# A change to a kernel

A Trainium2 kernel in raw Bass. Each change is traced through the code before it is run; then its result is given, and at the end why.

## The inputs

From the reference program:

~~~python
kernel_name = 'mk_vit_tower_d1_tok_img1024_r4_2910c6'
~~~

The reference program's inputs, by name, type and shape:

~~~text
x: float32 [32, 512, 256, 4]
L0_tok_weight: float32 [256, 4]
L0_tok_weighted_sum: float32 [256, 256]
L0_attn_Wq: float32 [256, 256]
L0_attn_bq: float32 [256]
L0_attn_Wk: float32 [256, 256]
L0_attn_bk: float32 [256]
L0_attn_Wv: float32 [256, 256]
L0_attn_bv: float32 [256]
L0_attn_Wo: float32 [256, 256]
L0_attn_bo: float32 [256]
L0_attn_Wpk: float32 [256, 256]
L0_attn_bpk: float32 [256]
L0_attn_Wpq: float32 [256, 256]
L0_attn_bpq: float32 [256]
L0_attn_rel_emb: float32 [128, 256]
L0_attn_ln_g: float32 [256]
L0_attn_ln_b: float32 [256]
L0_ffn_router_w: float32 [256, 8]
L0_ffn_router_b: float32 [8]
L0_ffn_w1: float32 [8, 256, 1024]
L0_ffn_b1: float32 [8, 1024]
L0_ffn_w2: float32 [8, 1024, 256]
L0_ffn_b2: float32 [8, 256]
~~~

## The kernel

This version passes the check below. Parts that the changes do not touch are left out, as marked.

~~~python
from contextlib import ExitStack
import numpy as np
import concourse.bass as bass
from concourse import mybir
F32 = mybir.dt.float32
BF16 = mybir.dt.bfloat16
I32 = mybir.dt.int32
U32 = mybir.dt.uint32
ALU = mybir.AluOpType
ACT = mybir.ActivationFunctionType
AX = mybir.AxisListType
P = 128
S = 512
H = 256
ND = 4
NH = 16
HD = H // NH
QT = S // P
HC = H // P
SPAN = 64
NP = 2 * SPAN
DFF = 1024
NE = 8
TOPK = 512
FC = DFF // P
CT = TOPK // P
EPS = 1e-5
# ... lines 28 to 39 stand in the diff
ST = SLOTS * HD
PLAIN = 3
# ... lines 42 to 49 stand in the diff
NG = NH // GH
NS = NH // SH
VROW = HD + 1
CROW = 32
XG = H + NE
BITS = 30
def after(eng, sem, count):
    if not isinstance(count, int) or count > 0:
        eng.wait_ge(sem, count)
def settled(eng, sem, count, passed):
    after(eng, sem, count)
    if not isinstance(count, int):
        eng.sem_inc(passed, 1)
def peeled(eng, steps, body):
    body(0, steps == 1)
    if steps > 2:
        with eng.Fori(1, steps - 1, 1) as i:
# ... lines 67 to 69 left out
def build(nc, io, B):
    T = B * S
    NT = T // P
    with ExitStack() as top:
        def sem(name):
            return top.enter_context(nc.semaphore(name))
        def dram(name, shape, dt=F32):
            return nc.dram_tensor(name, shape, dt).ap()
        passed = sem("passed")
# ... lines 79 to 84 left out
        d_skew = dram("d_skew", (RING, P, PITCH))
# ... lines 86 to 90 left out
        with ExitStack() as ctx:
            project(nc, io, B, ctx, sem, passed, d_tab, d_plain, d_stack, d_kterm, d_v, d_h)
        with ExitStack() as ctx:
            attend(nc, io, B, ctx, sem, passed, d_tab, d_plain, d_stack, d_kterm, d_v, d_skew, d_ctx)
        with ExitStack() as ctx:
            scores = ctx.enter_context(nc.sbuf_tensor("scores", [P, NE, NT], F32))
            with ExitStack() as inner:
                output(nc, io, B, inner, sem, passed, scores, d_h, d_ctx, d_share, d_xg)
# ... lines 99 to 101 left out
            w_in = [sem(f"e_w_in{u}") for u in range(2)]
# ... lines 103 to 106 left out
            with ExitStack() as inner:
                choose(nc, io, NT, inner, sem, passed, scores, chosen, d_scores, d_floor, load_expert)
            with ExitStack() as inner:
                experts(nc, io, T, inner, sem, passed, chosen, d_xg, w1, w2, b2, w_in, load_expert)
def project(nc, io, B, ctx, sem, passed, d_tab, d_plain, d_stack, d_kterm, d_v, d_h):
    def sb(name, shape, dt=F32):
        return ctx.enter_context(nc.sbuf_tensor("p_" + name, shape, dt))
    def ps(name, shape):
        return ctx.enter_context(nc.psum_tensor("p_ps_" + name, shape, F32))
    mix = sb("mix", [P, ND * HC, H])
    ident = sb("ident", [P, P])
# ... lines 118 to 125 left out
    x_in = [sem(f"p_x_in{u}") for u in range(2)]
    with ExitStack() as tctx:
        def tsb(name, shape, dt=F32):
            return tctx.enter_context(nc.sbuf_tensor("t_" + name, shape, dt))
        def tps(name, shape):
            return tctx.enter_context(nc.psum_tensor("t_ps_" + name, shape, F32))
# ... lines 132 to 138 left out
        ends = tsb("ends", [P, 2])
# ... lines 140 to 149 left out
        t_turn = tps("turn", [P, S])
# ... lines 151 to 153 left out
        t_low = tps("low", [2 * NH, 2 * TW])
        t_in, t_const, t_dve, t_pe, t_pool, t_out = (
            sem("t_" + n) for n in ("in", "const", "dve", "pe", "pool", "out"))
# ... lines 157 to 172 left out
        with nc.Block() as block:
# ... lines 174 to 248 left out
            def _(pe):
# ... lines 250 to 260 left out
                for w in range(2):
                    for c in range(HC):
                        of = pos[:, w, c * P:(c + 1) * P]
# ... lines 264 to 291 left out
    m_t = ps("m_t", [2 * NH, S])
# ... lines 293 to 304 left out
    with nc.Block() as block:
# ... lines 306 to 334 left out
        def _(pe):
# ... lines 336 to 345 left out
            def turn(n):
                after(pe, xn_done, n + 1)
                after(pe, turnA, n)
                after(pe, turnD, n)
                for c in range(HC):
                    for t in range(QT):
                        mm = pe.transpose(m_turn[:, c, t * P:(t + 1) * P], xn[:, t, c * P:(c + 1) * P], ident[:])
                    mm.then_inc(turn_done, 1)
# ... lines 354 to 369 left out
            def project_v(n):
                for half in range(2):
                    after(pe, v_kept, 2 * n + half)
                    for t in range(2):
                        at = (2 * half + t) * P
# ... lines 375 to 397 left out
        def _(act):
            def keep_h(n, i, u, half):
# ... lines 400 to 403 left out
                nc.scalar.activation(h_sb[:, u, 2 * half:2 * half + 2], m_h[:, 2 * half:2 * half + 2],
                                     ACT.Identity).then_inc(h_kept, 1)
            def keep_turned(n):
                after(act, turn_done, HC * n + 1)
                nc.scalar.activation(xnT[:, 0], m_turn[:, 0], ACT.Identity).then_inc(turnA, 1)
            def keep_qk(n, i, u, m):
# ... lines 410 to 417 left out
                if m < HC:
                    nc.scalar.activation(full_q[:, c], src, ACT.Identity, bias=qk_bias[:, 0, c:c + 1])
                    ins = nc.scalar.activation(part_q[:, u, 0, c], src, ACT.Identity,
                                               bias=qk_bias[:, 0, c:c + 1])
                else:
                    for out in (full_k[:, c], part_k[:, u, 0, c]):
                        nc.scalar.activation(out[:, 0:S], src, ACT.Identity, bias=qk_bias[:, 2, c:c + 1])
                        ins = nc.scalar.activation(out[:, S:], src[:, 0:KW - S], ACT.Identity,
                                                   bias=qk_bias[:, 3, c:c + 1])
                ins.then_inc(qk_kept, 1)
            def keep_terms(n):
# ... lines 429 to 432 left out
                nc.scalar.activation(part_t[:, 0], m_t[:], ACT.Identity, bias=kterm_bias[:]).then_inc(t_kept, 1)
# ... lines 434 to 451 left out
        def _(pool):
# ... lines 453 to 456 left out
            def lower(n, u, m):
                c = m % HC
                after(pool, qk_kept, CH * n + m + 1)
                after(pool, parts_done, (CH + 1) * (n - 1) + m + 1 if not isinstance(n, int) or n else 0)
                left, full, part = ((rest_q[:, c], full_q[:, c], part_q[:, u, 0, c]) if m < HC else
                                    (rest_k[:, c], full_k[:, c], part_k[:, u, 0, c]))
                nc.gpsimd.tensor_tensor(left, full, part, ALU.subtract).then_inc(low_done, 1)
            def batch(n, u, more):
# ... lines 465 to 469 left out
                nc.gpsimd.tensor_tensor(full_t[:], full_t[:], part_t[:, 0], ALU.subtract).then_inc(low_done, 1)
# ... lines 471 to 476 left out
        def _(dve):
# ... lines 478 to 494 left out
            def keep_turned(n):
                after(dve, turn_done, HC * n + 2)
                nc.vector.tensor_copy(xnT[:, 1], m_turn[:, 1]).then_inc(turnD, 1)
            def keep_v(n, half):
# ... lines 499 to 501 left out
                nc.vector.tensor_tensor(
# ... lines 503 to 505 left out
                    ALU.add).then_inc(v_kept, 1)
            def split(n, u, m):
                c = m % HC
                after(dve, low_done, (CH + 1) * n + m + 1)
                if m < HC:
                    a, mid, low = rest_q[:, c], part_q[:, u, 1, c], part_q[:, u, 2, c]
                elif m < CH:
                    a, mid, low = rest_k[:, c], part_k[:, u, 1, c], part_k[:, u, 2, c]
                else:
                    a, mid, low = full_t[:], part_t[:, 1], part_t[:, 2]
                nc.vector.tensor_copy(mid, a).then_inc(mid_done, 1)
                after(dve, mid_done, (CH + 1) * n + m + 1)
                nc.vector.tensor_tensor(low, a, mid, ALU.subtract).then_inc(parts_done, 1)
            def batch(n, u, more):
# ... lines 520 to 531 left out
                keep_v(n, 1)
                split(n, u, 3)
                split(n, u, CH)
            dve.wait_ge(v_const, 1)
            moments_of(0, 0, 0)
            moments_of(0, 0, 1)
            spread_of(0)
            norm(0, 0)
            def body(i, last):
                batch(2 * i, 0, True)
                batch(2 * i + 1, 1, not last)
            peeled(dve, pairs, body)
# ... lines 544 to 562 stand in the diff
    m_tab = ps("m_tab", [P, 2, 2, TW])
# ... lines 564 to 588 stand in the diff
    def early(b, hh, lag):
        return isinstance(b, int) and b == 0 and hh < lag
    with nc.Block() as block:
# ... lines 592 to 598 stand in the diff
                    sp.dma_start(tabs[j * HD:(j + 1) * HD, w],
                                 d_tab[w, part].rearrange("(h d) x -> d h x", d=HD)).then_inc(const_in, 16)
            sp.wait_ge(zeroed_p, 2)
            sp.dma_start(tabs[ST + 3:, 1], d_plain).then_inc(const_in, 16)
            def load_stack(b, g):
                u = g % SR
                for j in range(SLOTS):
                    sp.dma_start(stack[j * HD:(j + 1) * HD, u],
                                 d_stack[b, j, g * SH * HD:(g + 1) * SH * HD].rearrange("(h d) x -> d h x", d=HD)
                                 ).then_inc(stack_in[u], 16)
                sp.dma_start(stack[ST:ST + 3, u, :, S:], d_kterm[b, :, g * SH:(g + 1) * SH]
                             ).then_inc(stack_in[u], 16)
            def load_values(b, half):
                sp.dma_start(values[:, half],
# ... lines 613 to 651 stand in the diff
                for hh in range(NH):
                    n = NH * b + hh
                    if not (last and hh + NEXT >= NH):
                        m = hh + NEXT
                        read_tables(n + NEXT, b + m // NH, m % NH)
                    if hh % SH == 0:
                        g = hh // SH + SR - 1
                        if not (last and g >= NS):
# ... lines 660 to 666 stand in the diff
                    if hh == NH // 2 + TURN + GH and not last:
                        settled(sp, pv_done, n - TURN - GH, passed)
                        load_values(b + 1, 0)
                    if hh % GH == (KEPT + 1) % GH and not early(b, hh, KEPT):
                        store_ctx(b, (hh - KEPT) // GH)
            peeled(sp, B, body)
            for g in (NG - 2, NG - 1):
                store_ctx(B - 1, g)
# ... lines 675 to 716 stand in the diff
            def tables(n, b, hh, part):
# ... lines 718 to 724 stand in the diff
                    mm = pe.matmul(m_tab[:, w, k], stack[0:rows, g % SR, hh % SH, at:at + P], tabs[0:rows, w, hh],
                                   start=True, stop=True)
                mm.then_inc(tab_done, 1)
            def scores(n, hh, t):
                if t == 0:
                    after(pe, filled, 2 * (n + 1))
                after(pe, s_kept, QT * n + t - 1)
                bank = m_s[:, t % 2]
                row = stack[0:ST + 3, hh // SH % SR, hh % SH]
                q = row[:, t * P:(t + 1) * P]
                far = max(0, t - 1) * P
                if far:
                    pe.matmul(bank[:, 0:far], q, row[:, 2 * S:2 * S + far], start=True, stop=False,
                              skip_group_check=True)
                pe.matmul(bank[:, far:], q, row[:, S + far:2 * S], start=not far, stop=False,
# ... lines 740 to 754 stand in the diff
                half = g // (NG // 2)
                if k == 0:
# ... lines 757 to 768 stand in the diff
                    tables(m, 0, m, part)
# ... lines 770 to 784 stand in the diff
            peeled(pe, B, body)
            for lag in range(TURN, 0, -1):
                context(HEADS - 2 * GH, B - 1, NG - 2, GH - lag)
                for k in range(QT):
                    turn(HEADS - lag, NH - lag, k)
            for k in range(QT):
# ... lines 791 to 841 stand in the diff
        def _(dve):
            nc.vector.memset(tabs[ST:, 1], 0.0).then_inc(zeroed_p, 1)
# ... lines 844 to 903 stand in the diff
    def ps(name, shape):
        return ctx.enter_context(nc.psum_tensor("o_ps_" + name, shape, F32))
    ident, wo = sb("ident", [P, P]), sb("wo", [P, HC, H])
    bo_row, wr, br_row = sb("bo_row", [P, H]), sb("wr", [P, HC, NE]), sb("br_row", [P, NE])
    minus_half = sb("minus_half", [P, QT])
    h_in, h_new = sb("h_in", [P, 2, QT, H]), sb("h_new", [P, 2, QT, H])
    c_in, shares = sb("c_in", [P, 2, HC, S]), sb("shares", [P, 2, HC, S])
    ctxn = sb("ctxn", [P, 2, HC, S])
    stats, moments = sb("stats", [P, QT, 6]), sb("moments", [P, QT, 2])
    var_eps, rstd = sb("var_eps", [P, QT]), sb("rstd", [P, QT])
    xg, xT = sb("xg", [P, 2, QT, XG]), sb("xT", [P, HC, S])
    logits, expd = sb("logits", [P, QT, NE]), sb("expd", [P, QT, NE])
    top_of, total, share = sb("top_of", [P, QT]), sb("total", [P, QT]), sb("share", [P, QT])
    m_o, m_turn, m_r = ps("m_o", [P, 2, QT, H]), ps("m_turn", [P, HC, S]), ps("m_r", [P, QT, NE])
# ... lines 918 to 921 left out
    const_in, half_set = sem("o_const_in"), sem("o_half_set")
    sums_in, inverted = sem("o_sums_in"), sem("o_inverted")
    sums_out = [sem(f"o_sums_out{u}") for u in range(2)]
    batch_in = [sem(f"o_batch_in{u}") for u in range(2)]
    h_stored = [sem(f"o_h_stored{u}") for u in range(2)]
    xg_stored = [sem(f"o_xg_stored{u}") for u in range(2)]
    (scaled, o_done, h_added, h_done, st_done, mo_done, ve_done, rs_done, xn_done, turn_done,
     turned, r_done, soft, exp_done, xg_done) = (sem("o_" + n) for n in (
# ... lines 930 to 938 left out
    with nc.Block() as block:
        @block.sync
        def _(sp):
            first = d_ctx[0, 0, HD]
# ... lines 943 to 945 left out
            for dst, src in consts:
                sp.dma_start(dst, src).then_inc(const_in, 16)
            def load_inputs(n, u):
                sp.dma_start(h_in[:, u], d_h[n].rearrange("(t p) o -> p t o", p=P)).then_inc(batch_in[u], 16)
                for c in range(HC):
                    at = d_ctx[n, c * (NG // HC)]
# ... lines 952 to 954 left out
            def load_shares(n, u):
                for c in range(HC):
                    of = d_share[n, c * (NH // HC)]
# ... lines 958 to 992 left out
        def _(pool):
            nc.gpsimd.memset(minus_half[:], -0.5).then_inc(half_set, 1)
            pool.wait_ge(half_set, 1)
            pool.wait_ge(const_in, 16 * len(consts))
            def scale_context(n, i, u):
                after(pool, batch_in[u], 16 * LOADS * (i + 1))
                after(pool, o_done, n - 1)
                nc.gpsimd.tensor_tensor(ctxn[:, u], c_in[:, u], shares[:, u], ALU.mult).then_inc(scaled, 1)
            def add_bias(n, u):
                nc.gpsimd.tensor_tensor(h_in[:, u], h_in[:, u], bo_row[:].unsqueeze(1).to_broadcast([P, QT, H]),
                                        ALU.add).then_inc(h_added, 1)
# ... lines 1004 to 1021 left out
        def _(pe):
# ... lines 1023 to 1030 left out
            def turn(n, u):
                after(pe, xn_done, n + 1)
                after(pe, turned, HC * n)
                for c in range(HC):
                    for t in range(QT):
                        mm = pe.transpose(m_turn[:, c, t * P:(t + 1) * P], xg[:, u, t, c * P:(c + 1) * P],
                                          ident[:])
                    mm.then_inc(turn_done, 1)
# ... lines 1039 to 1046 left out
            pe.wait_ge(const_in, 16 * len(consts))
# ... lines 1048 to 1058 left out
        def _(act):
            def body(i, last):
                for u in range(2):
                    n = 2 * i + u
                    for c in range(HC):
                        after(act, turn_done, HC * n + c + 1)
                        after(act, r_done, n)
                        nc.scalar.activation(xT[:, c], m_turn[:, c], ACT.Identity).then_inc(turned, 1)
# ... lines 1067 to 1122 left out
def choose(nc, io, NT, ctx, sem, passed, scores, chosen, d_scores, d_floor, load_expert):
    def sb(name, shape, dt=F32):
        return ctx.enter_context(nc.sbuf_tensor("c_" + name, shape, dt))
    def ps(name, shape):
        return ctx.enter_context(nc.psum_tensor("c_ps_" + name, shape, F32))
    ET = NE * NT
    before = sb("before", [P, P], BF16)
# ... lines 1130 to 1148 left out
    low, high = sb("low", [P, NE, NT], BF16), sb("high", [P, NE, NT], BF16)
# ... lines 1150 to 1161 left out
    ROUND = 5
    START = 4
    with nc.Block() as block:
# ... lines 1165 to 1203 left out
        def _(dve):
# ... lines 1205 to 1242 left out
            def ranks():
                below = m_below[:].rearrange("p g x -> p (g x)")
                every = m_all[:].rearrange("p g x -> p (g x)")
                flat = lambda x: x[:].rearrange("p e t -> p (e t)")
# ... lines 1247 to 1265 left out
            for e in range(NE):
# ... lines 1267 to 1269 left out
                of = lambda digits, n: digits[:, e].unsqueeze(1).to_broadcast([P, n, NT])
# ... lines 1271 to 1285 left out
def experts(nc, io, T, ctx, sem, passed, chosen, d_xg, w1, w2, b2, w_in, load_expert):
    def sb(name, shape, dt=F32):
        return ctx.enter_context(nc.sbuf_tensor("e_" + name, shape, dt))
    def ps(name, shape):
        return ctx.enter_context(nc.psum_tensor("e_ps_" + name, shape, F32))
    ident = sb("ident", [P, P])
# ... lines 1292 to 1297 left out
    const_in = sem("e_const_in")
    rows_in = [sem(f"e_rows_in{u}") for u in range(2)]
    (picked, gated, turn_done, turnA, turnD, one_done, one_kept, two_done, two_kept, ready, added) = (
        sem("e_" + n) for n in ("picked", "gated", "turn_done", "turnA", "turnD", "one_done", "one_kept",
# ... lines 1302 to 1304 left out
    with nc.Block() as block:
        @block.sync
        def _(sp):
            sp.dma_start(ident[:], io["ident"]).then_inc(const_in, 16)
            sp.dma_start(b1[:], io["b1T"]).then_inc(const_in, 16)
# ... lines 1310 to 1316 left out
        def _(pool):
# ... lines 1318 to 1324 left out
            def add_to_out(e, u):
                for c in range(CT):
                    settled(pool, ready, CT * e + c + 1, passed)
                    nc.gpsimd.indirect_dma_start(
                        out=out_rows, out_offset=bass.IndirectOffsetOnAxis(ap=index[:, u, c:c + 1], axis=0),
                        in_=result[:, u, c], in_offset=None, compute_op=ALU.add).then_inc(added, 16)
# ... lines 1331 to 1340 left out
        def _(pe):
            pe.wait_ge(const_in, 32)
            def turn(e, i, u):
                after(pe, rows_in[u], 16 * CT * (i + 1))
                after(pe, turnA, e)
                after(pe, turnD, e)
                for c in range(HC):
                    for t in range(CT):
                        mm = pe.transpose(m_turn[:, c, t * P:(t + 1) * P], rows[:, u, t, c * P:(c + 1) * P],
                                          ident[:])
                    mm.then_inc(turn_done, 1)
# ... lines 1352 to 1375 left out
        def _(act):
            act.wait_ge(const_in, 32)
            def keep_turned(e):
                after(act, turn_done, HC * e + 1)
                nc.scalar.activation(rowsT[:, 0], m_turn[:, 0], ACT.Identity).then_inc(turnA, 1)
            keep_turned(0)
            def body(i, last):
                for u in range(2):
                    e = 2 * i + u
                    after(act, two_done, CT * e)
                    for f in range(FC):
                        after(act, one_done, FC * e + f + 1)
                        nc.scalar.activation(hidden[:, f], m_1[:, f % 2], ACT.Relu,
                                             bias=b1[:, e, f:f + 1]).then_inc(one_kept, 1)
# ... lines 1390 to 1395 left out
        def _(dve):
# ... lines 1397 to 1400 left out
            def keep_turned(e, u):
                after(dve, turn_done, HC * e + 2)
                nc.vector.tensor_copy(rowsT[:, 1], m_turn[:, 1]).then_inc(turnD, 1)
                nc.vector.tensor_copy(gate[:, u], rows[:, u, :, H + e]).then_inc(gated, 1)
            def body(i, last):
                for u in range(2):
# ... lines 1407 to 1411 left out
                    for t in range(CT):
# ... lines 1413 to 1416 left out
                        nc.vector.tensor_scalar(result[:, u, t], result[:, u, t], gate[:, u, t:t + 1], None,
                                                ALU.mult).then_inc(ready, 1)
# ... lines 1419 to 1424 left out
def distances():
# ... lines 1426 to 1428 left out
    far = np.ceil(np.log(np.maximum(a, 1) / mid) / np.log((reach - 1) / mid) * (mid - 1) - 1e-6) + mid
    bucket = np.where(a <= mid, d, far * np.sign(d)).astype(np.int64)
    return np.clip(bucket + SPAN, 0, NP - 1)
def shape_constants(B):
    row = distances()
    low, high = row[0], row[-1]
    assert (row[:S - TLOW] == low).all() and (row[S - 2 + TLOW:] == high).all()
    pick = np.zeros((P, 2, TW), np.float32)
    for x in range(TW):
        d = x - TLOW
        for w, of in ((0, -d), (1, d)):
            pick[row[of + S - 1], w, x] += 1
            pick[low, w, x] -= 1
    ends = np.zeros((P, 2), np.float32)
    ends[low, 0] = ends[high, 1] = 1
    p = np.arange(P)
    own = np.zeros((P, HC, NH), np.float32)
    for c in range(HC):
        own[p, c, (c * P + p) // HD] = 1
# ... lines 1448 to 1454 stand in the diff
            "place": np.ascontiguousarray(place)}
def kernel(**inputs):
    import concourse.bacc as bacc
    from concourse.bass_utils import run_bass_kernel_spmd
    g = {k.replace("L0_", "").replace("attn_", "").replace("ffn_", ""): np.asarray(v) for k, v in inputs.items()}
    B = g["x"].shape[0]
    turn = np.ascontiguousarray
    arrays = {
        "xT": turn(g["x"].transpose(0, 3, 2, 1)),
        "tok_weight": turn(g["tok_weight"].T), "wsT": turn(g["tok_weighted_sum"].T),
        "bq_col": turn(g["bq"].reshape(HC, P).T), "bk_col": turn(g["bk"].reshape(HC, P).T),
        "b1T": turn(g["b1"].reshape(NE, FC, P).transpose(2, 0, 1)),
        **{k: turn(g[k]) for k in ("Wq", "Wk", "Wv", "Wo", "Wpk", "Wpq", "bv", "bo", "bpk", "bpq", "rel_emb",
# ... lines 1468 to 1471 left out
    io = {k: nc.dram_tensor("in_" + k, a.shape, mybir.dt.from_np(a.dtype), kind="ExternalInput").ap()
# ... lines 1473 to 1477 left out
~~~

## The check

Each version is built for the chip and then run in the instruction-level simulator with its race detector on. The run must end, and the outputs must be finite and agree with the reference within bounds. A version can fail by a data race, a semaphore race, a deadlock, NaN or inf, wrong values, a read of memory that it has not written, or a refusal by the build. The simulator fills memory that was never written with NaN and refuses most reads of bytes that still belong to an earlier tile. The race detector takes semaphore waits and drains, with what follows from them, as order. Queue order serves between TensorE's matmuls and transposes, except in the row-tile case below; on another engine it does not order a compute instruction's write after an earlier compute instruction's read, whatever the distance. It also counts as data races, when nothing orders them, two engines on one PSUM bank and 32-partition quadrant, reads included; two matmuls from different row tiles of one tiling mode into one bank and quadrant; and two Pool instructions in which different Q7 cores both read or both write the same 16 partitions, the cores being counted from each operand's start partition. A wait on an engine's compute instruction covers its earlier compute instructions. Most reads of SBUF or PSUM bytes last written under another tensor's name are refused, padding included.

## Change 1, to the kernel above

~~~diff
--- before.py
+++ after.py
@@ -28,12 +28,9 @@
 SCALE = float(1.0 / np.sqrt(np.float32(HD * 3)))
 TLOW = P
 TW = 2 * TLOW
-NEAR = 3 * P
-PAIR = 2 * NEAR + P
-PITCH = 4 * PAIR
+ROW = QT * TW + P
+PITCH = 2 * ROW
 AHEAD = 4
-BLOCKS = 11
-START_OF = (0, 2, 6, 9)
 SLOTS = 6
 SIDE_A = (0, 0, 1, 0, 2, 1)
 SIDE_B = (0, 1, 0, 2, 0, 1)
@@ -42,8 +39,9 @@
 KW = S + S // 2
 SW = S + KW
 RING = 4
-LEAD = 4
-NEXT = 2
+LEAD = 5
+NEXT = 3
+SCORED = 4
 SH = 2
 SR = 4
 GH = 4
@@ -544,19 +542,19 @@
 def attend(nc, io, B, ctx, sem, passed, d_tab, d_plain, d_stack, d_kterm, d_v, d_skew, d_ctx):
     def sb(name, shape, dt=F32):
         return ctx.enter_context(nc.sbuf_tensor("a_" + name, shape, dt))
-    def ps(name, shape):
-        return ctx.enter_context(nc.psum_tensor("a_ps_" + name, shape, F32))
+    def ps(name, shape, dt=F32):
+        return ctx.enter_context(nc.psum_tensor("a_ps_" + name, shape, dt))
+    SLOT, ORIGIN, RAW, BACK = 28, 2 + 7, (0, 12), 2 + AHEAD * 28
+    RIGHT, LEFT, OTHER, HOLES = (1, 11, 9), (-7, -1, 5), -5, (-6, 20)
     ident = sb("ident", [P, P])
-    past = sb("past", [P, 2, P])
+    past = sb("past", [P, 2, P], I32)
     tabs = sb("tabs", [ST + 3 + PLAIN, 2, NH, TW], BF16)
     stack = sb("stack", [ST + 3 + PLAIN, SR, SH, SW], BF16)
     skew_in = sb("skew_in", [P, 2, 2, QT, TW])
-    bias = sb("bias", [P, 2 + AHEAD * 2 * BLOCKS + 2, P])
-    beyond = sb("beyond", [P, 2, 2 * (QT - 1), P])
-    scored = sb("scored", [P, 2, QT, S])
+    bias = sb("bias", [P, BACK + 2, P])
+    high = sb("high", [P, AHEAD, 2, QT - 1])
+    scored = sb("scored", [P, SCORED, QT, S])
     top_of = sb("top_of", [P, 2, QT])
-    shift = sb("shift", [P, 2, QT])
-    probs = sb("probs", [P, 2, QT, S])
     probsT = sb("probsT", [P, GH, QT, S])
     values = sb("values", [P, 2, QT, NH // 2, VROW])
     ctx_sb = sb("ctx_sb", [P, 2, S])
@@ -564,25 +562,28 @@
     m_s = ps("m_s", [P, 2, S])
     m_t = ps("m_t", [P, 2, S])
     m_ctx = ps("m_ctx", [P, S])
-    const_in, zeroed, zeroed_p, zero_out = (sem("a_" + n) for n in ("const_in", "zeroed", "zeroed_p", "zero_out"))
+    m_past = ps("m_past", [P, 2, P], I32)
+    const_in, past_in, zeroed, zeroed_p, past_kept = (
+        sem("a_" + n) for n in ("const_in", "past_in", "zeroed", "zeroed_p", "past_kept"))
     stack_in = [sem(f"a_stack_in{u}") for u in range(SR)]
     values_in = [sem(f"a_values_in{u}") for u in range(2)]
     skew_out = [sem(f"a_skew_out{u}") for u in range(2)]
     bias_in = [sem(f"a_bias_in{u}") for u in range(AHEAD)]
-    (tab_done, tab_c, tab_p, beyond_done, filled, s_done, s_kept, shifted, exp_done, turn_done, turnA, turnD,
+    (tab_done, tab_kept, high_kept, parted, filled, s_done, s_kept, lowered, turn_done, turned,
      pv_done, ctx_kept, ctx_out) = (sem("a_" + n) for n in (
-         "tab_done", "tab_c", "tab_p", "beyond_done", "filled", "s_done", "s_kept", "shifted", "exp_done",
-         "turn_done", "turnA", "turnD", "pv_done", "ctx_kept", "ctx_out"))
+         "tab_done", "tab_kept", "high_kept", "parted", "filled", "s_done", "s_kept", "lowered",
+         "turn_done", "turned", "pv_done", "ctx_kept", "ctx_out"))
     STACKS = SLOTS + 1
     HEADS = B * NH
+    PARTS = 5
     TURN = 2
     KEPT = TURN + 2 * GH - 1
     scratch = d_skew.tensor
     flat = bias[:]
     def blocks(first, *dims):
         return bass.AP(flat.tensor, flat.offset + first * P, [list(flat.ap[0]), *([a * P, c] for a, c in dims), [1, P]])
-    def block_of(hh, w, t, k):
-        return 2 + (hh % AHEAD * 2 + w) * BLOCKS + START_OF[t] + k - max(0, t - 1)
+    def origin(hh):
+        return ORIGIN + hh % AHEAD * SLOT
     def turned_at(g, j, k):
         a, c = (k, j) if g % 2 else (j, k)
         return probsT[:, a, c]
@@ -592,7 +593,7 @@
         @block.sync
         def _(sp):
             sp.dma_start(ident[:], io["ident"]).then_inc(const_in, 16)
-            sp.dma_start(past[:], io["past"]).then_inc(const_in, 16)
+            sp.dma_start(past[:], io["past"]).then_inc(past_in, 16)
             for w in range(2):
                 for j in range(SLOTS):
                     part = (SIDE_B if w == 0 else SIDE_A)[j]
@@ -613,39 +614,30 @@
                              d_v[b].rearrange("(t p) x -> p t x", p=P)[
                                  :, :, half * NH // 2 * VROW:(half + 1) * NH // 2 * VROW]
                              .rearrange("p t (h r) -> p t h r", r=VROW)).then_inc(values_in[half], 16)
-            def write_tables(n, hh):
-                u, slot = hh % 2, hh % RING
-                for kept in (tab_c, tab_p):
-                    settled(sp, kept, 2 * (n + 1), passed)
-                for t in range(2):
-                    sp.dma_start(bass.AP(scratch, slot * P * PITCH + t * NEAR, [[PITCH + 1, P], [PAIR, 4], [1, TW]]),
-                                 skew_in[:, u].rearrange("p w (a t) x -> p (w a) t x", a=2)[:, :, t]
-                                 ).then_inc(skew_out[u], 16)
+            def write_tables(n, hh, par):
+                u, slot = par % 2, par % RING
+                settled(sp, tab_kept, 4 * (n + 1), passed)
+                sp.dma_start(bass.AP(scratch, slot * P * PITCH, [[PITCH + 1, P], [ROW, 2], [1, QT * TW]]),
+                             skew_in[:, u].rearrange("p w t x -> p w (t x)")).then_inc(skew_out[u], 16)
             def read_tables(n, b, hh):
                 u, v, slot = hh % 2, hh % AHEAD, hh % RING
-                settled(sp, skew_out[u], 32 * (NH // 2 * b + hh // 2 + 1), passed)
+                settled(sp, skew_out[u], 16 * (NH // 2 * b + hh // 2 + 1), passed)
                 settled(sp, s_kept, QT * (n - AHEAD + 1), passed)
-                sp.dma_start(flat[:, block_of(hh, 0, 0, 0):block_of(hh, 0, 0, 0) + 2 * BLOCKS].rearrange(
-                    "p (w c) x -> p w (c x)", w=2),
-                    bass.AP(scratch, slot * P * PITCH + P, [[PITCH, P], [2 * PAIR, 2], [1, BLOCKS * P]])
-                ).then_inc(bias_in[v], 16)
+                raw = bass.AP(flat.tensor, flat.offset + origin(hh) * P,
+                              [list(flat.ap[0]), [(RAW[1] - RAW[0]) * P, 2], [1, 7 * P]])
+                sp.dma_start(raw, bass.AP(scratch, slot * P * PITCH + P, [[PITCH, P], [ROW, 2], [1, 7 * P]])
+                             ).then_inc(bias_in[v], 16)
             def store_ctx(b, g):
                 settled(sp, ctx_kept, NG * b + g + 1, passed)
                 to = d_ctx[b, g] if g >= 0 else d_ctx[b - 1, NG + g]
                 sp.dma_start(to, ctx_sb[:, g % 2]).then_inc(ctx_out, 16)
             sp.wait_ge(zeroed_p, 4)
-            load_stack(0, 0)
-            sp.wait_ge(zeroed, 1)
-            for slot in range(RING):
-                sp.dma_start(d_skew[slot], scored[:].rearrange("p u t x -> p (u t x)")[:, 0:PITCH]
-                             ).then_inc(zero_out, 16)
-            for g in range(1, SR - 1):
+            for g in range(SR - 1):
                 load_stack(0, g)
             load_values(0, 0)
             load_values(0, 1)
-            sp.wait_ge(zero_out, 16 * RING)
             for m in range(LEAD):
-                write_tables(m, m)
+                write_tables(m, m, m)
                 if m >= LEAD - NEXT:
                     read_tables(m - LEAD + NEXT, 0, m - LEAD + NEXT)
             def body(b, last):
@@ -660,7 +652,7 @@
                             settled(sp, s_done, QT * n, passed)
                             load_stack(b + g // NS, g % NS)
                     if not (last and hh + LEAD >= NH):
-                        write_tables(n + LEAD, (hh + LEAD) % NH)
+                        write_tables(n + LEAD, (hh + LEAD) % NH, hh + LEAD)
                     if hh == TURN + GH and not early(b, hh, NH):
                         settled(sp, pv_done, n - hh, passed)
                         load_values(b, 1)
@@ -675,42 +667,45 @@
             sp.wait_ge(ctx_out, 16 * NG * B)
         @block.gpsimd
         def _(pool):
-            nc.gpsimd.memset(scored[:], 0.0).then_inc(zeroed, 1)
-            for at in (0, 2 + AHEAD * 2 * BLOCKS):
+            for at in (0, BACK):
                 nc.gpsimd.memset(bias[:, at:at + 2], 0.0).then_inc(zeroed, 1)
-            pool.wait_ge(const_in, 16 * (3 + 2 * SLOTS))
-            def constants(n, hh):
-                u = hh % 2
-                after(pool, filled, 2 * (n - 1))
-                for w, kept in ((0, tab_c), (1, tab_p)):
-                    after(pool, kept, 2 * (n + 1))
-                    high = skew_in[:, u, w, 1:QT, 0:1] if w == 0 else skew_in[:, u, w, 0:QT - 1, TW - 1:TW]
-                    nc.gpsimd.tensor_tensor(beyond[:, u, 3 * w:3 * w + 3], past[:, w].unsqueeze(1).to_broadcast([P, QT - 1, P]),
-                                            high.to_broadcast([P, QT - 1, P]), ALU.mult).then_inc(beyond_done, 1)
-            def fill(n, b, hh):
-                u, v = hh % 2, hh % AHEAD
-                after(pool, bias_in[v], 16 * (NH // AHEAD * b + hh // AHEAD + 1))
-                after(pool, beyond_done, 2 * (n + 1))
-                low, far = block_of(hh, 0, 1, 0), block_of(hh, 1, 1, 2)
-                step = block_of(hh, 0, 2, 1) - low
-                four = blocks(low, (far - low, 2), (step, 2))
-                add = beyond[:, u]
-                nc.gpsimd.tensor_tensor(four, four, bass.AP(add.tensor, add.offset, [
-                    list(add.ap[0]), [4 * P, 2], [P, 2], [1, P]]), ALU.add).then_inc(filled, 1)
-                last, first = block_of(hh, 0, 3, 2), block_of(hh, 1, 0, 1)
-                two = blocks(last, (first - last, 2))
-                nc.gpsimd.tensor_tensor(two, two, beyond[:, u, 2:4], ALU.add).then_inc(filled, 1)
+            for v in range(AHEAD):
+                for at in HOLES:
+                    nc.gpsimd.memset(bias[:, origin(v) + at], 0.0).then_inc(zeroed, 1)
+            def keep_high(n, par):
+                u, v = par % 2, par % AHEAD
+                after(pool, filled, 2 * (n - AHEAD + 1))
+                settled(pool, tab_kept, 4 * (n + 1), passed)
+                ends = skew_in[:, u, 0, 1:QT, 0:1]
+                step = QT * TW + TW - 1 - TW
+                nc.gpsimd.tensor_copy(high[:, v], bass.AP(ends.tensor, ends.offset, [
+                    list(ends.ap[0]), [step, 2], [TW, QT - 1]])).then_inc(high_kept, 1)
+            def part(n, b, hh):
+                v = hh % AHEAD
+                settled(pool, bias_in[v], 16 * (NH // AHEAD * b + hh // AHEAD + 1), passed)
+                r = origin(hh)
+                for out, of, right, count in (
+                        ((RIGHT[1], 1), 3, True, 1), ((RIGHT[2], 1), 5, True, 1), ((LEFT[0], LEFT[1] - LEFT[0]), 1, False, 2),
+                        ((OTHER, 1), RAW[1] + 1, False, 3), ((RIGHT[0], 1), 1, True, 1)):
+                    if out[0] == RIGHT[0]:
+                        settled(pool, parted, PARTS * (n + 1) - 1, passed)
+                    sign = 1 if right else -1
+                    nc.gpsimd.affine_select(
+                        blocks(r + out[0], (out[1], count)), blocks(r + of, (2, count)),
+                        pattern=[[0, count], [-sign, P]], base=0, channel_multiplier=sign,
+                        compare_op=ALU.is_gt if right else ALU.is_ge, fill=none).then_inc(parted, 1)
+            none = pool.to_reg(0.0)
             for m in range(LEAD):
+                keep_high(m, m)
                 if m >= LEAD - NEXT:
-                    fill(m - LEAD + NEXT, 0, m - LEAD + NEXT)
-                constants(m, m)
+                    part(m - LEAD + NEXT, 0, m - LEAD + NEXT)
             def body(b, last):
                 for hh in range(NH):
                     n = NH * b + hh
                     if not (last and hh + NEXT >= NH):
-                        fill(n + NEXT, b + (hh + NEXT) // NH, (hh + NEXT) % NH)
+                        part(n + NEXT, b + (hh + NEXT) // NH, (hh + NEXT) % NH)
                     if not (last and hh + LEAD >= NH):
-                        constants(n + LEAD, (hh + LEAD) % NH)
+                        keep_high(n + LEAD, hh + LEAD)
             peeled(pool, B, body)
         @block.tensor
         def _(pe):
@@ -718,7 +713,7 @@
                 g, w, half = hh // SH, part % 2, part // 2
                 if hh % SH == 0 and part == 0:
                     after(pe, stack_in[g % SR], 16 * STACKS * (NS // SR * b + g // SR + 1))
-                after(pe, (tab_c, tab_p)[w], 2 * n + half)
+                after(pe, tab_kept, 4 * n + part - 1)
                 for k in range(2):
                     at = (S if w else 0) + (2 * half + k) * P
                     rows = ST + 3 + PLAIN if w else ST
@@ -740,15 +735,16 @@
                           skip_group_check=True)
                 near = [k for k in range(QT) if abs(k - t) <= 1]
                 for k in near:
-                    mm = pe.matmul(bank[:, k * P:(k + 1) * P], bias[:, block_of(hh, 1, k, t)], ident[:], start=False, stop=(k == near[-1]), is_transpose=True,
-                                   skip_group_check=True)
+                    at = origin(hh) + (OTHER + t if k > t else RAW[1] + t + k)
+                    mm = pe.matmul(bank[:, k * P:(k + 1) * P], bias[:, at], ident[:], start=False,
+                                   stop=(k == near[-1]), is_transpose=True, skip_group_check=True)
                 mm.then_inc(s_done, 1)
             def turn(n, hh, k):
                 if k == 0:
-                    after(pe, exp_done, QT * (n + 1))
-                after(pe, (turnA, turnD)[k % 2], 2 * n + k // 2)
+                    after(pe, lowered, QT * (n + 1))
+                after(pe, turned, QT * n + k - 1)
                 for t in range(QT):
-                    mm = pe.transpose(m_t[:, k % 2, t * P:(t + 1) * P], probs[:, hh % 2, t, k * P:(k + 1) * P],
+                    mm = pe.transpose(m_t[:, k % 2, t * P:(t + 1) * P], scored[:, hh % SCORED, t, k * P:(k + 1) * P],
                                       ident[:])
                 mm.then_inc(turn_done, 1)
             def context(n, b, g, k):
@@ -757,12 +753,12 @@
                     if g % (NG // 2) == 0:
                         after(pe, values_in[half], 16 * (b + 1))
                     after(pe, ctx_kept, NG * b + g)
-                after(pe, (turnA, turnD)[k % 2], 2 * (n + GH - 1) + k // 2 + 1)
+                after(pe, turned, QT * (n + GH - 1) + k + 1)
                 for j in range(GH):
                     mm = pe.matmul(m_ctx[j * CROW:j * CROW + VROW], values[:, half, k, (g * GH + j) % (NH // 2)],
                                    turned_at(g, j, k), start=(k == 0), stop=(k == QT - 1), skip_group_check=True)
                 mm.then_inc(pv_done, 1)
-            pe.wait_ge(const_in, 16 * (3 + 2 * SLOTS))
+            pe.wait_ge(const_in, 16 * (2 + 2 * SLOTS))
             pe.wait_ge(zeroed_p, 4)
             for m in range(LEAD):
                 for part in range(4):
@@ -770,15 +766,13 @@
             def body(b, last):
                 for hh in range(NH):
                     n, m = NH * b + hh, hh + LEAD
-                    old = not early(b, hh, TURN)
-                    behind = (n - TURN, (hh - TURN) % NH)
                     for t in range(QT):
                         scores(n, hh, t)
                         if t == 0 and not early(b, hh, TURN + GH):
                             k, at = (hh - TURN) % GH, hh - TURN - (hh - TURN) % GH - GH
                             context(n - TURN - k - GH, b - 1 if at < 0 else b, at % NH // GH, k)
-                        if old:
-                            turn(behind[0], behind[1], t)
+                        if not early(b, hh, TURN):
+                            turn(n - TURN, (hh - TURN) % NH, t)
                         if t < 2 and not (last and m >= NH):
                             for part in (2 * t, 2 * t + 1):
                                 tables(n + LEAD, b + m // NH, m % NH, part)
@@ -791,51 +785,41 @@
                 context(HEADS - GH, B - 1, NG - 1, k)
         @block.scalar
         def _(act):
-            def keep_tables(n, hh, half):
-                u = hh % 2
-                after(act, tab_done, 4 * n + 2 * half + 1)
-                if half == 0:
-                    wait_tables(act, skew_out, n, hh)
-                    after(act, beyond_done, 2 * (n - 1))
-                nc.scalar.activation(skew_in[:, u, 0, 2 * half:2 * half + 2], m_tab[:, 0], ACT.Identity
-                                     ).then_inc(tab_c, 1)
-            def exponent(n, hh, t):
-                u = hh % 2
-                if t == 0:
-                    after(act, shifted, n + 1)
-                    after(act, turn_done, QT * (n - 1))
-                nc.scalar.activation(probs[:, u, t], scored[:, u, t], ACT.Exp, bias=shift[:, u, t:t + 1],
-                                     scale=SCALE).then_inc(exp_done, 1)
-            def keep_turned(n, hh, k):
+            def keep_tables(n, par, part):
+                u, w, half = par % 2, part % 2, part // 2
+                after(act, tab_done, 4 * n + part + 1)
+                if part == 0:
+                    wait_tables(act, skew_out, n, par)
+                    after(act, high_kept, n - 1)
+                nc.scalar.activation(skew_in[:, u, w, 2 * half:2 * half + 2], m_tab[:, w], ACT.Identity
+                                     ).then_inc(tab_kept, 1)
+            def exponent(n, hh, k):
                 after(act, turn_done, QT * n + k + 1)
                 after(act, pv_done, n - GH + 1)
-                nc.scalar.activation(turned_at(hh // GH, hh % GH, k), m_t[:, 0], ACT.Identity).then_inc(turnA, 1)
+                nc.scalar.activation(turned_at(hh // GH, hh % GH, k), m_t[:, k % 2], ACT.Exp, scale=SCALE
+                                     ).then_inc(turned, 1)
             def keep_context(b, g):
                 after(act, pv_done, GH * (NG * b + g + 1))
                 after(act, ctx_out, 16 * (NG * b + g))
                 nc.scalar.activation(ctx_sb[:, g % 2], m_ctx[:], ACT.Identity).then_inc(ctx_kept, 1)
             for m in range(LEAD):
-                for half in range(2):
-                    keep_tables(m, m, half)
+                for part in range(4):
+                    keep_tables(m, m, part)
             def body(b, last):
                 for hh in range(NH):
                     n, m = NH * b + hh, hh + LEAD
-                    old = not early(b, hh, TURN)
                     for t in range(QT):
-                        if not early(b, hh, 1):
-                            exponent(n - 1, (hh - 1) % NH, t)
                         if t == 2 and hh % GH == KEPT % GH and not early(b, hh, KEPT):
                             keep_context(b, (hh - KEPT) // GH)
-                        if old and t % 2 == 0:
-                            keep_turned(n - TURN, (hh - TURN) % NH, t)
+                        if not early(b, hh, TURN):
+                            exponent(n - TURN, (hh - TURN) % NH, t)
                         if t < 2 and not (last and m >= NH):
-                            keep_tables(n + LEAD, m % NH, t)
+                            for part in (2 * t, 2 * t + 1):
+                                keep_tables(n + LEAD, m, part)
             peeled(act, B, body)
-            for t in range(QT):
-                exponent(HEADS - 1, NH - 1, t)
             for lag in range(TURN, 0, -1):
-                keep_turned(HEADS - lag, NH - lag, 0)
-                keep_turned(HEADS - lag, NH - lag, 2)
+                for k in range(QT):
+                    exponent(HEADS - lag, NH - lag, k)
             for g in (NG - 2, NG - 1):
                 keep_context(B - 1, g)
         @block.vector
@@ -844,60 +828,50 @@
             nc.vector.memset(m_ctx[:], 0.0).then_inc(zeroed_p, 1)
             nc.vector.memset(stack[ST:, 0, :, 0:2 * S], 1.0).then_inc(zeroed_p, 1)
             nc.vector.memset(stack[ST:, 1:, :, 0:2 * S], 1.0).then_inc(zeroed_p, 1)
-            dve.wait_ge(zeroed, 3)
-            def keep_tables(n, hh, half):
-                u = hh % 2
-                after(dve, tab_done, 4 * n + 2 * half + 2)
-                if half == 0:
-                    wait_tables(dve, skew_out, n, hh)
-                    after(dve, beyond_done, 2 * (n - 1))
-                nc.vector.tensor_copy(skew_in[:, u, 1, 2 * half:2 * half + 2], m_tab[:, 1]).then_inc(tab_p, 1)
+            dve.wait_ge(past_in, 16)
+            nc.vector.tensor_copy(m_past[:], past[:]).then_inc(past_kept, 1)
+            dve.wait_ge(zeroed, 2 + AHEAD * len(HOLES))
+            dve.wait_ge(past_kept, 1)
+            def fill(n, hh):
+                v, r = hh % AHEAD, origin(hh)
+                after(dve, high_kept, n + 1)
+                settled(dve, parted, PARTS * (n + 1), passed)
+                for w, (at, step) in enumerate(((LEFT[0], LEFT[1] - LEFT[0]), (RAW[1] + 1, 2))):
+                    nc.vector.copy_predicated(
+                        blocks(r + at, (step, QT - 1)), m_past[:, w].unsqueeze(1).to_broadcast([P, QT - 1, P]),
+                        high[:, v, w].unsqueeze(2).to_broadcast([P, QT - 1, P])).then_inc(filled, 1)
             def add_bias(n, hh, t):
-                u = hh % 2
+                r = origin(hh)
                 if t == 0:
                     after(dve, filled, 2 * (n + 1))
-                    after(dve, exp_done, QT * (n - 1))
+                    after(dve, turn_done, QT * (n - SCORED + 1))
                 settled(dve, s_done, QT * n + t + 1, passed)
-                if t == 0:
-                    first = block_of(hh, 0, 0, 0)
-                    extra = blocks(first, (2 + AHEAD * 2 * BLOCKS - first, 2), (1, 2))
-                elif t == QT - 1:
-                    extra = blocks(0, (block_of(hh, 0, t, 2), 2), (1, 2))
-                else:
-                    extra = blocks(block_of(hh, 0, t, t - 1) - (t - 1), (2, 2), (1, 2))
-                split = lambda x: x.rearrange("p (c k x) -> p c k x", c=2, k=2)
-                nc.vector.tensor_tensor_reduce(split(scored[:, u, t]), split(m_s[:, t % 2]), extra, 1.0,
-                                               -3.0e38, ALU.add, ALU.max, top_of[:, u, t:t + 1]
-                                               ).then_inc(s_kept, 1)
-            def shift_of(n, hh):
-                u = hh % 2
-                after(dve, s_kept, QT * (n + 1))
-                nc.vector.tensor_scalar(shift[:, u], top_of[:, u], -SCALE, None, ALU.mult).then_inc(shifted, 1)
-            def keep_turned(n, hh, k):
-                after(dve, turn_done, QT * n + k + 1)
-                after(dve, pv_done, n - GH + 1)
-                nc.vector.tensor_copy(turned_at(hh // GH, hh % GH, k), m_t[:, 1]).then_inc(turnD, 1)
-            for m in range(LEAD):
-                for half in range(2):
-                    keep_tables(m, m, half)
+                extra = (blocks(r, (BACK - r, 2), (1, 2)), blocks(r + LEFT[0], (9, QT)), blocks(r + HOLES[0], (5, QT)),
+                         blocks(0, (r + LEFT[2], 2), (1, 2)))[t]
+                split = lambda x: (x.rearrange("p (c x) -> p c x", c=QT) if 0 < t < QT - 1 else
+                                   x.rearrange("p (c k x) -> p c k x", c=2, k=2))
+                nc.vector.tensor_tensor_reduce(
+                    split(scored[:, hh % SCORED, t]), split(m_s[:, t % 2]), extra, 1.0, -3.0e38, ALU.add, ALU.max,
+                    top_of[:, hh % 2, t:t + 1]).then_inc(s_kept, 1)
+            def lower(n, hh, t):
+                at = scored[:, hh % SCORED, t]
+                settled(dve, s_kept, QT * n + t + 1, passed)
+                nc.vector.tensor_scalar(at, at, top_of[:, hh % 2, t:t + 1], None, ALU.subtract).then_inc(lowered, 1)
+            fill(0, 0)
             def body(b, last):
                 for hh in range(NH):
-                    n, m = NH * b + hh, hh + LEAD
+                    n = NH * b + hh
                     for t in range(QT):
                         add_bias(n, hh, t)
-                        if t == QT - 1:
-                            shift_of(n, hh)
-                        if t % 2 and not early(b, hh, TURN):
-                            keep_turned(n - TURN, (hh - TURN) % NH, t)
-                        if t < 2 and not (last and m >= NH):
-                            keep_tables(n + LEAD, m % NH, t)
+                        if t:
+                            lower(n, hh, t - 1)
+                        if t == 1 and not (last and hh == NH - 1):
+                            fill(n + 1, (hh + 1) % NH)
+                    lower(n, hh, QT - 1)
             peeled(dve, B, body)
-            for lag in range(TURN, 0, -1):
-                keep_turned(HEADS - lag, NH - lag, 1)
-                keep_turned(HEADS - lag, NH - lag, 3)
 def wait_tables(eng, skew_out, n, hh):
     if not (isinstance(n, int) and n < 2):
-        eng.wait_ge(skew_out[hh % 2], 16 * (n - hh % 2))
+        eng.wait_ge(skew_out[hh % 2], 8 * (n - hh % 2))
 def output(nc, io, B, ctx, sem, passed, scores, d_h, d_ctx, d_share, d_xg):
     def sb(name, shape, dt=F32):
         return ctx.enter_context(nc.sbuf_tensor("o_" + name, shape, dt))
@@ -1448,7 +1422,7 @@
     place = np.stack([np.broadcast_to(np.arange(B * QT, dtype=np.float32), (P, B * QT)),
                       np.broadcast_to(p[:, None].astype(np.float32), (P, B * QT))], 1)
     return {"pick": pick, "ends": ends, "own": own, "ident": np.eye(P, dtype=np.float32),
-            "past": np.stack([p[None, :] < p[:, None], p[None, :] >= p[:, None]], 1).astype(np.float32),
+            "past": np.stack([p[None, :] < p[:, None], p[None, :] >= p[:, None]], 1).astype(np.int32),
             "group": (p[:, None] * NE // P == p[None, :] * NE // P).astype(np.float32),
             "before": (p[:, None] < p[None, :]).astype(np.float32),
             "iota": np.ascontiguousarray(np.broadcast_to(p.astype(np.float32), (P, P))),
~~~

### Trace

1. The hunks in order.
 - Constants: PITCH becomes 2\*ROW = 2304, LEAD 4→5, NEXT 2→3, SCORED = 4, RING stays 4.
 - Buffers: `bias` has 116 blocks in slots of 28, `past` is I32, `high` is new, `scored` has 4 slots, `beyond`, `shift` and `probs` are gone, and `m_past` is a new PSUM tensor.
 - Semaphores: `past_in`, `past_kept`, `tab_kept`, `high_kept`, `parted`, `lowered` and `turned` replace older ones. `origin` replaces `block_of`.
 - SP: one write DMA per head, one read of 2x7 blocks, no zeroing of `d_skew`.
 - Pool: hole memsets, `keep_high`, and `part` with five `affine_select`.
 - PE: waits on `tab_kept`, `lowered` and `turned`; new bias indices.
 - ACT: keeps all tables; Exp reads `m_t`.
 - DVE: `fill` by `copy_predicated`, new `extra`, `lower`. `wait_tables` counts by 8. Host `past` is int32.

2. Does the space fit? SBUF: 512+1024+16384+20480+16384+59392+96+32768+32+32768+4352+4096 = 188288 bytes, against about 212992. PSUM: 2+2+2+1 banks plus one for `m_past` = 8. Both fit.

3. Does the skew read touch unwritten DRAM? Row p of a slot is written at columns p..p+1023 of each ROW of 1152 and read at 128..1023. For p = 0 and p = 127 the read lies inside the written span. The highest write is 1152+127+1023 = 2302, below 2304. Dropping the zeroing is sound.

4. Do the block indices agree? Relative to r, raw w=0 is 0..6 and raw w=1 is 12..18. Odd raw block j holds tile (j+1)/2's left part where c≥p and tile (j-1)/2's right part where c<p.
 - t=0 reads r, r+1, 114, 115.
 - t=1 reads -7, 2, 11, 20.
 - t=2 reads -6, -1, 4, 9.
 - t=3 reads 0, 1, r+5, r+6.
 Each matches the left, diagonal, right or zero block. Block r+5 stays raw where c≥p and `fill` overwrites c<p. For w=1, k=t gives 12+2t, t=k+1 gives 13+2k, and k=t+1 gives -5+t, copied from 13+2t. Slots span r-7..r+20: 2..29, up to 86..113. They are disjoint, and BACK is 114.

5. Are the selects right? `right` keeps p-c>0 and the other form keeps c-p≥0. The in-place write of r+1 follows the read of r+1 by the LEFT select, and `settled(pool, parted, PARTS * (n + 1) - 1, passed)` separates them. `keep_high` steps from [w0,t1,x0] to [w1,t0,x255]: 1024-256+255 = 1023, equal to `QT * TW + TW - 1 - TW`. The register fill is created before the first call; its legality as an argument rests on the builder.

6. Are mask and holes written first? `past_in` reaches 16, then the copy, then `past_kept`. `zeroed` gets 2+8 = 10, which is what DVE waits for. The mask write is 4-byte, which the Trainium skill's PSUM page requires, and `copy_predicated` has one PSUM input. `const_in` now totals 1+12+1 = 14 transfers, and PE waits for 16\*14.

7. Is the table path in PSUM ordered? PE part q waits for `tab_kept` 4n+q-1, so part q-2 of the same bank is kept. ACT waits for 4n+q+1. `skew_in[u]` is reused at head n after `skew_out` 8\*(n-n%2): n=4 gives 32, writes 0 and 2. It also waits for `high_kept` n-1, which is `keep_high(n-2)`. Closed.

8. Is the `d_skew` ring ordered? `write_tables(n)` overwrites slot n%4, last read by `read_tables(n-4)`. SP's own wait is `settled(sp, tab_kept, 4 * (n + 1), passed)`. In the steady state, `keep_tables(n)` needs `high_kept` n-1, so `keep_high(n-2)`. The body runs `part(n-4)` before `keep_high(n-2)`: at body head 2, write(7) needs `keep_high(5)`, which follows `part(3)` and its wait on `bias_in[3]`. That closes exactly, with no slack.

9. Does the prologue give the same chain? With LEAD = 5 SP issues write 0, write 1, write 2, read 0, write 3, read 1, write 4, read 2. Write 4 goes to slot 0, whose reader is read 0. Its wait is `tab_kept` 20. ACT's `keep_tables(4)` waits for `tab_done`, `skew_out[0]` ≥ 32 (writes 0 and 2) and `high_kept` ≥ 3 (`keep_high(2)`). Pool's prologue runs `keep_high(m, m)` first and `part` second, so `keep_high(2)` precedes `part(0)`, the only Pool wait on `bias_in[0]`.

10. Can another edge close it? PE's `tables(4, ...)` come before any `scores`, so no `filled` wait is involved; they wait for `tab_kept` and `stack_in`. `keep_high(4)` waits for `filled` 2, which implies `part(0)`, but neither `tab_kept` 20 nor SP's write waits for `keep_high(4)`. `read_tables(1)` waits for `skew_out[1]` only. Its `s_kept` count is negative and vanishes. Nothing waits for `bias_in[0]` before write 4.

11. Does the shared SP queue order them? The DMA page of the Trainium skill says two DMAs through one engine are not ordered in general: a later completion implies only that an earlier descriptor on that same queue finished reading, nothing orders the 16 engines, and the completion semaphore is the author's ordering. Write 4 and read 0 differ in shape and skew, and the check takes semaphore waits as order. Read 0 (columns 128..1023 of slot 0) and write 4 overlap in DRAM with no edge.

12. Further trips: write 5 over read 1 needs `keep_high(3)`, which precedes `part(1)`; write 6 over read 2 needs `keep_high(4)`, which precedes `part(2)`. Write 5 over read 1 has the same gap. From write 7 on the order holds.

13. Remaining reuse. `scored` waits for `turn_done` 4(n-3), head n-4. `top_of` reuse is covered because `lower(n-1, 0)` waits for `s_kept` of an `add_bias` later in the queue than `lower(n-2, 3)`. `m_t` waits for `turned` 4n+k-1. `high[v]` waits for `filled` 2(n-3). `bias` slots wait for `s_kept` 4(n-3), which follows PE's reads through `s_done`. No wait cycle appears: `keep_high(4)` needs `fill(0)`, which needs `part(0)`, earlier on Pool.

14. Weighing: arithmetic, space and the other semaphores hold. The one fault is the missing order between read 0 and write 4 on `d_skew` slot 0, present on every schedule since no wait connects them. It comes in the prologue, before any score is computed. The forecast is a data race in DRAM; the doubt is whether the detector grants order to two DMAs of one queue.

Verdict before the run: it fails with a data race (chance of passing: 13 in 100).

### Result

The version passed the check.

## Why change 1 passed

A near version failed with a semaphore race:

~~~text
SemaphoreRace: DVE (I-8080) waits for semaphore $135 a_const_in >= 32, which can be met by SP (I-1795) (incremented it to 16), SP (I-1796) (incremented it to 32) and also by SP (I-1801) (incremented it to 112), SP (I-1802) (incremented it to 128): on hardware the wait may pass after either.
~~~

From that version to this one:

~~~diff
--- before.py
+++ after.py
@@ -564,5 +564,6 @@
     m_ctx = ps("m_ctx", [P, S])
     m_past = ps("m_past", [P, 2, P], I32)
-    const_in, zeroed, zeroed_p, past_kept = (sem("a_" + n) for n in ("const_in", "zeroed", "zeroed_p", "past_kept"))
+    const_in, past_in, zeroed, zeroed_p, past_kept = (
+        sem("a_" + n) for n in ("const_in", "past_in", "zeroed", "zeroed_p", "past_kept"))
     stack_in = [sem(f"a_stack_in{u}") for u in range(SR)]
     values_in = [sem(f"a_values_in{u}") for u in range(2)]
@@ -593,5 +594,5 @@
         def _(sp):
             sp.dma_start(ident[:], io["ident"]).then_inc(const_in, 16)
-            sp.dma_start(past[:], io["past"]).then_inc(const_in, 16)
+            sp.dma_start(past[:], io["past"]).then_inc(past_in, 16)
             for w in range(2):
                 for j in range(SLOTS):
@@ -758,5 +759,5 @@
                                    turned_at(g, j, k), start=(k == 0), stop=(k == QT - 1), skip_group_check=True)
                 mm.then_inc(pv_done, 1)
-            pe.wait_ge(const_in, 16 * (3 + 2 * SLOTS))
+            pe.wait_ge(const_in, 16 * (2 + 2 * SLOTS))
             pe.wait_ge(zeroed_p, 4)
             for m in range(LEAD):
@@ -828,5 +829,5 @@
             nc.vector.memset(stack[ST:, 0, :, 0:2 * S], 1.0).then_inc(zeroed_p, 1)
             nc.vector.memset(stack[ST:, 1:, :, 0:2 * S], 1.0).then_inc(zeroed_p, 1)
-            dve.wait_ge(const_in, 32)
+            dve.wait_ge(past_in, 16)
             nc.vector.tensor_copy(m_past[:], past[:]).then_inc(past_kept, 1)
             dve.wait_ge(zeroed, 2 + AHEAD * len(HOLES))
~~~

The easiest place to break is the load of `past`. DVE copies it to `m_past` early, while the table loads may still be in flight. `dve.wait_ge(past_in, 16)` counts a semaphore with a single DMA, so 16 means that `past` has landed.

The near version put `past` on `const_in` and used `dve.wait_ge(const_in, 32)`. Its message says that I-1795 and I-1796 can meet the wait, but so can later SP increments, I-1801 and I-1802 among them. The Trainium skill's DMA page gives the rule: DMAs in flight on one semaphore can fill each other's count. PE's `16 * (2 + 2 * SLOTS)` is safe because it is the full total: 1 + 12 + 1 = 14 transfers.

The feared overlap of read 0 and write 4 in `d_skew` has no semaphore edge, yet it drew no report. Both DMAs run on SP's queue with 128 rows outermost. `[[PITCH + 1, P], [ROW, 2], [1, QT * TW]]` keeps row p's write inside row p, with a top column of 2302 below 2304. By the DMA page's split, the same SDMA engine likely handles row p in both. There the earlier read finishes before the later write completes. The detector's own rule for this pair is not printed.

On a chip. No chip run of this version is shown, and a pass in the simulator leaves that open.

The trace in hindsight. Step 11 went wrong. It set aside its own quoted rule, that on one queue a later completion implies an earlier descriptor has finished reading, by stating "Write 4 and read 0 differ in shape and skew". It never checked which engine takes which row. The printed patterns show 128 rows outermost on both sides of both DMAs and each row's write ending within its own PITCH, so the cross-engine objection likely does not apply. The warning against two ordered DMAs concerns a read after a write; this is a write after a read.

Step 14 then called the gap a race on every schedule, and the verdict rests on that. The missing semaphore edges in steps 9 and 10 were counted correctly; the passing version has the same gaps, and no race was reported. Step 6 gave the right counts for `past_in` and `const_in` but did not say why a separate semaphore was needed.

To carry over. When a consumer that needs one DMA out of several in flight waits for it directly, check that it waits on that DMA's own semaphore, or on a count of the shared semaphore for which every increment not counted is ordered after the wait or after the counted increments; the full total is the simplest such count. Before calling a DMA write after a DMA read on one queue a race, work out whether the overlapping rows fall on the same SDMA engine.
